# A change to a kernel

A Trainium2 kernel in raw Bass for eight cores. Each change is traced through the code before it is run; then its result is given, and at the end why.

## The inputs

From the reference program:

~~~python
kernel_name = 'mk_xattn_seq_d2_seqx_r8_250fe8'
~~~

The reference program's inputs, by name, type and shape, before any split over the cores:

~~~text
x: float32 [4, 256, 256]
ctx_2048: float32 [4, 256, 256]
mask_Bx1xSxS2_ff0: float32 [4, 1, 256, 256]
L0_xattn_ln1_scale: float32 [256]
L0_xattn_ln1_offset: float32 [256]
L0_xattn_wq1: float32 [256, 2048]
L0_xattn_bq1: float32 [2048]
L0_xattn_wk1: float32 [256, 2048]
L0_xattn_bk1: float32 [2048]
L0_xattn_wv1: float32 [256, 2048]
L0_xattn_bv1: float32 [2048]
L0_xattn_wo1: float32 [2048, 256]
L0_xattn_bo1: float32 [256]
L0_xattn_bias_k1: float32 [1, 1, 16, 128]
L0_xattn_bias_v1: float32 [1, 1, 16, 128]
L0_xattn_ln2_scale: float32 [256]
L0_xattn_ln2_offset: float32 [256]
L0_xattn_wq2: float32 [256, 2048]
L0_xattn_bq2: float32 [2048]
L0_xattn_wk2: float32 [256, 2048]
L0_xattn_bk2: float32 [2048]
L0_xattn_wv2: float32 [256, 2048]
L0_xattn_bv2: float32 [2048]
L0_xattn_wo2: float32 [2048, 256]
L0_xattn_bo2: float32 [256]
L0_xattn_bias_k2: float32 [1, 1, 16, 128]
L0_xattn_bias_v2: float32 [1, 1, 16, 128]
L0_xattn_ln_mlp_scale: float32 [256]
L0_xattn_ln_mlp_offset: float32 [256]
L0_xattn_w_fc1: float32 [256, 1024]
L0_xattn_b_fc1: float32 [1024]
L0_xattn_w_fc2: float32 [1024, 256]
L0_xattn_b_fc2: float32 [256]
L1_xattn_Wq: float32 [256, 256]
L1_xattn_bq: float32 [256]
L1_xattn_Wk: float32 [256, 64]
L1_xattn_bk: float32 [64]
L1_xattn_Wv: float32 [256, 64]
L1_xattn_bv: float32 [64]
L1_xattn_Wo: float32 [256, 256]
L1_xattn_bo: float32 [256]
L1_xattn_gamma: float32 [256]
L1_xattn_beta: float32 [256]
~~~

## The kernel

This version passes the check below. Parts that the changes do not touch are left out, as marked.

~~~python
from contextlib import ExitStack
import concourse.bass as bass
from concourse import mybir
F32 = mybir.dt.float32
F32R = mybir.dt.float32r
ALU = mybir.AluOpType
ACT = mybir.ActivationFunctionType
AX = mybir.AxisListType
NCORES = 8
P = 128
B, S, D = 4, 256, 256
Q = B * S // NCORES
HALVES = S // Q
KC = D // P
TC = S // P
LN_EPS, L1_EPS = 1e-5, 1e-6
H, K = 16, 128
LAYERS = 2
HG = 2
NG = H // HG
GC = HG * K
GROUPS = LAYERS * NG
LAST = GROUPS - 1
T1 = S + 1
TP = S + 2
NKV = 2 * KC * GC
NPKV = NKV + 2 * GC
NQ, NO = KC * GC, HG * D
RAW_KV, SPLIT_KV = 3, 3
RAW_QO, SPLIT_QO = 3, 2
RING = NG
C_LS, C_LO, C_BK, C_LK, C_LV = H, H + KC, H + 2 * KC, 2 * H + 2 * KC, 3 * H + 2 * KC
NSCALED = H + 2 * KC
NCOL = 4 * H + 2 * KC
KVH, GR, HD = 8, 4, 8
NH = KVH * GR
REP = 4
BIG = 3.0e38
NPR = 3
F = 1024
FC = F // P
C_MLP = LAYERS * NCOL
C_B1 = C_MLP + 2 * KC
C_GQ = C_B1 + FC
NCOLS = C_GQ + KVH
R_BO, R_B2, R_L1BO, R_GAMMA, R_BETA, R_BKV = 0, 2 * D, 3 * D, 4 * D, 5 * D, 6 * D
KVW = 2 * KVH * HD
NROWS = R_BKV + KVW
NGW = KC * D + KC * KVW + GR * D
VW = 2 * KVH * HD
def key_value_jobs(G):
    if G == 0:
        return [("V", 1)], [], [], [], []
    if G < NG - 1:
        return [("K", G + 1), ("V", G + 1)], [], [], [], []
    if G == NG - 1:
        return [("K", 8), ("V", 8)], [("K", 9)], [("V", 9), ("K", 10), ("V", 10)], [("K", 11)], [("V", 11)]
    order = [("K", 12), ("V", 12), ("K", 13), ("V", 13), ("K", 14), ("K", 15), ("V", 14), ("V", 15)]
    return [order[G - NG]], [], [], [], []
def early_splits(G):
    if G < NG:
        return [G + 3]
    return {8: [13], 10: [14], 11: [15]}.get(G, [])
LATE_SPLITS = [11, 12]
def build(nc, x_d, ctx_d, wkv_d, wq_d, wo_d, cols_d, rows_d, mask_d, ident_d, w1_d, w2_d, gw_d, gmask_d, out_d):
    with ExitStack() as es:
        def sb(name, shape, dt=F32):
            return es.enter_context(nc.sbuf_tensor(name, shape, dt))
        def sbs(name, n, shape, dt=F32):
            return [sb(f"{name}{i}", shape, dt) for i in range(n)]
        def bank(name, shape):
            return es.enter_context(nc.psum_tensor(name, shape, F32))
        def sem(name):
            return es.enter_context(nc.semaphore(name))
        def sems(name, n):
            return [sem(f"{name}{i}") for i in range(n)]
        x, xb = sb("x", [P, D]), sb("xb", [P, D])
        ident, cols, rows = sb("ident", [P, P]), sb("cols", [P, NCOLS]), sb("rows", [P, NROWS])
# ... lines 79 to 88 left out
        gw = sb("gw", [P, NGW])
        keys_hi, keys_lo = sb("keys_hi", [P, RING * HG, TP], F32R), sb("keys_lo", [P, RING * HG, TP], F32R)
        lk = sb("lk", [P, LAYERS * H])
        values = sb("values", [P, RING, TC, GC])
        hT = sb("hT", [P, KC, Q])
        Qh, Ql = sbs("Qh", 2, [P, HG, Q], F32R), sbs("Ql", 2, [P, HG, Q], F32R)
        prob = sb("prob", [P, HG, T1])
        PT = sbs("PT", 2, [P, HG, TC, Q])
# ... lines 97 to 102 left out
        kvn, kn_hi = sb("kvn", [P, TC, KVW]), sb("kn_hi", [P, TC, KVH * HD], F32R)
        kn_lo = sb("kn_lo", [P, TC, KVH * HD])
        Kr = sb("Kr", [P, KVH, S])
        KP = sbs("KP", 4, [P, GR, S], F32R) + [
            w[:, :].rearrange("p (g t) -> p g t", g=GR) for i in (1, 2) for w in (wkvh[i], wkvl[i])]
        Kx = sb("Kx", [P, TC, KVH, REP * GR * HD])
        W4 = sb("W4", [P, KC, KVH, REP, GR * HD])
        QT = sb("QT", [P, KVH, Q], F32R)
        gnmax = sb("gnmax", [P, KVH, GR])
        gsum, grsum, table_use = sb("gsum", [P, KVH, GR]), sb("grsum", [P, KVH, GR]), sb("table_use", [P, 1])
        NPT = TC * GR * Q
        key_space = [k[:, :, :].rearrange("p h t -> p (h t)") for k in (keys_hi, keys_lo)]
        gPTh, gPTl = ([space[:, i * NPT:(i + 1) * NPT] for i in range(2)] for space in key_space)
        Vp = [space[:, 2 * NPT:2 * NPT + KVH * (VW + HD)] for space in key_space]
        scale_rows = prob[:, :, :].rearrange("p h t -> p (h t)")[:, 0:GR * VW].rearrange(
            "p (g r k d) -> p g r k d", g=GR, r=2, k=KVH)
        out_scale, Og = (pt[:, :, :, :].rearrange("p h t q -> p (h t q)") for pt in PT)
        w1 = wkv_ring[:, 0:KC * F].rearrange("p (k f) -> p k f", k=KC)
        w2 = wkv_ring[:, KC * F:KC * F + FC * D].rearrange("p (f d) -> p f d", f=FC)
        gprob = [wqo_ring[:, i * GR * S:(i + 1) * GR * S].rearrange("p (g t) -> p g t", g=GR) for i in range(NPR)]
# ... lines 123 to 125 left out
        Qb, Ob = bank("Qb", [P, 512]), bank("Ob", [P, 512])
        Sb = [bank(f"Sb{i}", [P, 512]) for i in range(2)]
        PTb, Wb = bank("PTb", [P, HG, TC, Q]), bank("Wb", [P, 512])
# ... lines 129 to 145 left out
        q_done, q_hi, q_lo, scored, max_done = (sem(n) for n in ("q_done", "q_hi", "q_lo", "scored", "max_done"))
# ... lines 147 to 151 left out
        gkv_done, kvn_ready, kn_hi_done, kn_lo_done = (
            sem(n) for n in ("gkv_done", "kvn_ready", "kn_hi_done", "kn_lo_done"))
        kx_ready, kx_turned, kr_out, kp_ready = (sem(n) for n in ("kx_ready", "kx_turned", "kr_out", "kp_ready"))
        vp_zeroed, vp_hi, vp_ready = sem("vp_zeroed"), sem("vp_hi"), sem("vp_ready")
        bq_scaled, w4_ready, xT_done, xT_out = sem("bq_scaled"), sem("w4_ready"), sem("xT_done"), sem("xT_out")
        table_used = sem("table_used")
        gq_done, gq_hi, gq_lo = sem("gq_done"), sem("gq_hi"), sem("gq_lo")
        g_scored, g_masked, g_exp, g_turned = sem("g_scored"), sem("g_masked"), sem("g_exp"), sem("g_turned")
        gpt_hi, gpt_lo, g_pv, g_rsum = sem("gpt_hi"), sem("gpt_lo"), sem("g_pv"), sem("g_rsum")
        scale_spread, scale_turned, scale_out = sem("scale_spread"), sem("scale_turned"), sem("scale_out")
        og_ready, last_done = sem("og_ready"), sem("last_done")
        centered, shifted, stored = sem("centered"), sem("shifted"), sem("stored")
        block = es.enter_context(nc.Block())
        def col(layer, c, n=1):
            return cols[:, layer * NCOL + c:layer * NCOL + c + n]
        def landed(J):
            return wkv_in[J % RAW_KV], (J // RAW_KV + (1 if J % RAW_KV else 0)) * 16
        def wk_at(w, kc, h):
            return w[:, kc * GC + h * K:kc * GC + (h + 1) * K]
        def wv_at(w, kc):
            return w[:, KC * GC + kc * GC:KC * GC + (kc + 1) * GC]
        def over_columns(col_ap, n, width):
            return col_ap.rearrange("p (n o) -> p n o", o=1).to_broadcast([P, n, width])
        gq_w = gw[:, 0:KC * D].rearrange("p (k c) -> p k c", k=KC)
        gkv_w = gw[:, KC * D:KC * (D + KVW)].rearrange("p (k c) -> p k c", k=KC)
        go_w = gw[:, KC * (D + KVW):].rearrange("p (g c) -> p g c", g=GR)
        def own_places(t, part):
            return Vp[t].rearrange("p (h c) -> p h c", c=VW + HD)[:, :, part * KVH * HD:part * KVH * HD + HD]
        def query_place(k):
            return [(Wb, 0, 1), (PTb_flat, 0, 2), (Qb, 0, 3), (Qb, 1, 3)][k] if k < 4 else (Ob, k - 4, 4)
        def grouped_scores(k, half):
            if k % 2 == 0:
                return Sb[half]
            return (Kb, Vb)[half][:, :, :].rearrange("p a b -> p (a b)")
        def grouped_turned(t):
            return (PTb[:, :, :, :].rearrange("p a b q -> p (a b) q"), Wb[:, :].rearrange("p (a q) -> p a q", q=Q))[t]
        @block.sync
        def _(sp):
            def load_wkv(J):
                if J == RAW_KV:
                    sp.wait_ge(k_done, 1)
                    sp.wait_ge(v_done, 1)
                elif J > RAW_KV:
                    sp.wait_ge(wkv_lo, J - RAW_KV)
                if J >= RAW_KV:
                    sp.wait_ge(vrow_ready, J - RAW_KV + 1)
                sp.dma_start(wkv[J % RAW_KV], wkv_d[J]).then_inc(wkv_in[J % RAW_KV], 16)
            def load_wq(G):
                if G >= RAW_QO:
                    sp.wait_ge(q_done, G - RAW_QO + 1)
                sp.dma_start(wq[G % RAW_QO], wq_d[G]).then_inc(wq_in[G % RAW_QO], 16)
            def load_wo(G):
                if G >= RAW_QO:
                    sp.wait_ge(wo_lo, G - RAW_QO + 1)
                sp.dma_start(wo[G % RAW_QO], wo_d[G]).then_inc(wo_in[G % RAW_QO], 16)
            half = KC * GC
            sp.dma_start(cT[:, :, :], ctx_d).then_inc(ctx_in, 16)
            sp.dma_start(wkv[0][:, 0:half], wkv_d[0][:, 0:half]).then_inc(wk0_in, 16)
            sp.dma_start(ident[:, :], ident_d).then_inc(ident_in, 16)
            sp.dma_start(cols[:, :], cols_d).then_inc(cols_in, 16)
            sp.dma_start(wkv[0][:, half:NKV], wkv_d[0][:, half:NKV]).then_inc(wv0_in, 16)
            load_wq(0)
            load_wkv(1)
            sp.dma_start(wkv[0][:, NKV:NPKV], wkv_d[0][:, NKV:NPKV]).then_inc(row0_in, 16)
            load_wq(1)
            load_wo(0)
            load_wkv(2)
            load_wkv(3)
            load_wq(2)
            load_wo(1)
            load_wo(2)
            sp.dma_start(gmask[:, :], gmask_d).then_inc(gmask_in, 16)
            sp.dma_start(rows[:, :], rows_d).then_inc(rows_in, 16)
            for J in range(RAW_KV + 1, 12):
                load_wkv(J)
                load_wq(J - 1)
                if J >= RAW_QO + 2:
                    load_wo(J - 2)
            sp.dma_start(gw[:, :], gw_d).then_inc(gw_in, 16)
            load_wkv(12)
            load_wo(10)
            load_wq(11)
            for J in range(13, GROUPS):
                load_wkv(J)
            sp.dma_start(mask[:, :], mask_d).then_inc(mask_in, 16)
            for J in range(12, GROUPS):
                load_wo(J - 1)
                load_wq(J)
            load_wo(LAST)
            sp.wait_ge(wkv_lo, LAST)
            sp.wait_ge(vrow_ready, GROUPS)
            sp.dma_start(w1, w1_d).then_inc(w1_in, 16)
            sp.dma_start(w2, w2_d).then_inc(w2_in, 16)
            sp.wait_ge(shifted, 1)
            sp.dma_start(out_d, y).then_inc(stored, 16)
            sp.wait_ge(stored, 16)
        @block.gpsimd
        def _(pool):
            pool.dma_start(x[:, :], x_d).then_inc(x_in, 16)
            pool.memset(minus_half[:, :], -0.5).then_inc(rstd_step, 1)
            def value_row(J):
                raw = wkv[J % RAW_KV]
                if J:
                    pool.wait_ge(*landed(J))
                if J >= SPLIT_KV:
                    pool.wait_ge(v_out, J - SPLIT_KV + 1)
                pool.tensor_tensor(vrow[J % SPLIT_KV][:, :], raw[:, NKV:NKV + GC], raw[:, NKV + GC:NPKV],
                                   ALU.subtract).then_inc(vrow_ready, 1)
            def split_wkv(J):
                i = J % SPLIT_KV
                pool.wait_ge(wkv_hi, J)
                pool.wait_ge(wkv_lo, J - 1)
                pool.tensor_tensor(wkvl[i][:, :], wkv[J % RAW_KV][:, 0:NKV], wkvh[i][:, :].bitcast(F32),
                                   ALU.subtract).then_inc(wkv_lo, 1)
                value_row(J)
            def learned_keys(layer):
                if layer:
                    pool.wait_ge(scored, NG)
                col2 = over_columns(lk[:, layer * H:(layer + 1) * H], H, 2)
                pool.tensor_copy(keys_hi[:, :, S:TP], col2).then_inc(lk_hi, 1)
                pool.wait_ge(lk_hi, layer + 1)
                pool.tensor_tensor(keys_lo[:, :, S:TP], col2, keys_hi[:, :, S:TP].bitcast(F32),
                                   ALU.subtract).then_inc(lk_ready, 1)
            def deviation(n, eps):
                pool.wait_ge(var_ready, n + 1)
                pool.tensor_scalar(rstd[:, :], mv[:, 1:2], eps, None, ALU.add).then_inc(rstd_step, 1)
                pool.wait_ge(rstd_step, n + 2)
                pool.tensor_tensor(rstd[:, :], rstd[:, :], minus_half[:, :], ALU.pow).then_inc(rstd_ready, 1)
            def residual(n, row):
                pool.wait_ge(rows_in, 16)
                pool.wait_ge(x_in, 16)
                if n:
                    pool.wait_ge(x_new, n)
                pool.tensor_tensor(xb[:, :], x[:, :], rows[:, row:row + D], ALU.add).then_inc(xb_ready, 1)
            def grouped_keys():
                pool.wait_ge(kvn_ready, 1)
                pool.tensor_copy(kn_hi[:, :, :], kvn[:, :, 0:KVH * HD]).then_inc(kn_hi_done, 1)
                pool.wait_ge(kn_hi_done, 1)
                pool.tensor_tensor(kn_lo[:, :, :], kvn[:, :, 0:KVH * HD], kn_hi[:, :, :].bitcast(F32),
                                   ALU.subtract).then_inc(kn_lo_done, 1)
                pool.wait_ge(kn_lo_done, 1)
                for t in range(TC):
# ... lines 294 to 296 left out
                        out = Kx[:, t, :, r * GR * HD:(r + 1) * GR * HD].rearrange("p h (g d) -> p h g d", d=HD)
                        pool.tensor_copy(out, src).then_inc(kx_ready, 1)
            def grouped_values():
                pool.wait_ge(scored, GROUPS)
                for t in range(TC):
                    pool.memset(Vp[t].bitcast(F32), 0.0).then_inc(vp_zeroed, 1)
                pool.wait_ge(vp_zeroed, TC)
                values_of = [kvn[:, t, KVH * HD:KVW].rearrange("p (h d) -> p h d", d=HD) for t in range(TC)]
                for t in range(TC):
                    pool.tensor_copy(own_places(t, 0), values_of[t]).then_inc(vp_hi, 1)
                pool.wait_ge(vp_hi, TC)
                for t in range(TC):
                    pool.tensor_tensor(own_places(t, 1), values_of[t], own_places(t, 0).bitcast(F32),
                                       ALU.subtract).then_inc(vp_ready, 1)
            def key_blocks(k):
                pool.wait_ge(kr_out, k // 2 + 1)
                if k >= 4:
                    pool.wait_ge(k_done, 15)
                    pool.wait_ge(v_done, 15)
                rows_k = Kr[:, k, :].rearrange("p (o t) -> p o t", o=1).to_broadcast([P, GR, S])
                head = gmask[:, :].rearrange("p (g o) -> p g o", o=1).to_broadcast([P, GR, S])
                pool.tensor_tensor(KP[k][:, :, :], rows_k, head, ALU.mult).then_inc(kp_ready, 1)
            deviation(0, LN_EPS)
            pool.wait_ge(cols_in, 16)
            for layer in range(LAYERS):
                pool.tensor_tensor(lk[:, layer * H:(layer + 1) * H], col(layer, C_LK, H), col(layer, C_BK, H),
                                   ALU.subtract).then_inc(lk_step, 1)
            pool.wait_ge(lk_step, LAYERS)
            learned_keys(0)
# ... lines 326 to 346 left out
            for kc in range(KC):
                pool.tensor_copy(W4[:, kc, :, :, :], gq_w[:, kc, :].rearrange("p (k o c) -> p k o c", k=KVH, o=1)
                                 .to_broadcast([P, KVH, REP, GR * HD])).then_inc(w4_ready, 1)
            grouped_values()
            deviation(2, LN_EPS)
# ... lines 352 to 354 left out
            residual(3, R_L1BO)
            for k in range(4, KVH):
                key_blocks(k)
            pool.wait_ge(g_rsum, 1)
            for part in range(2):
                pool.tensor_copy(scale_rows[:, :, part, :, :], grsum[:, :, :].rearrange("p k (g o) -> p g k o", o=1)
                                 .to_broadcast([P, GR, KVH, HD])).then_inc(scale_spread, 1)
            deviation(3, L1_EPS)
        @block.scalar
        def _(act):
            def key_hi(J):
                act.wait_ge(k_done, J + 1)
                if J >= RING:
                    act.wait_ge(scored, J - RING + 1)
                i = J % RING * HG
                act.activation(keys_hi[:, i:i + HG, 0:S], Kb[:, :, :], ACT.Copy).then_inc(k_hi, 1)
            def weights_hi(J):
                act.wait_ge(*landed(J))
                if J > SPLIT_KV:
                    act.wait_ge(k_done, J - SPLIT_KV + 1)
                    act.wait_ge(v_done, J - SPLIT_KV + 1)
                act.activation(wkvh[J % SPLIT_KV][:, :], wkv[J % RAW_KV][:, 0:NKV], ACT.Copy).then_inc(wkv_hi, 1)
            def output_weights_hi(G):
                act.wait_ge(wo_in[G % RAW_QO], (G // RAW_QO + 1) * 16)
                if G >= SPLIT_QO:
                    act.wait_ge(wo_done, G - SPLIT_QO + 1)
                act.activation(woh[G % SPLIT_QO][:, :], wo[G % RAW_QO],
                               ACT.Copy).then_inc(wo_hi, 1)
            def query_hi(G):
                layer, g = divmod(G, NG)
                act.wait_ge(q_done, G + 1)
                if G >= 2:
                    act.wait_ge(scored, G - 1)
                for h in range(HG):
                    ins = act.activation(Qh[G % 2][:, h, :], Qb[:, h * Q:(h + 1) * Q], ACT.Identity,
                                         bias=col(layer, g * HG + h))
                ins.then_inc(q_hi, 1)
            def output_hi(G):
                layer, g = divmod(G, NG)
                act.wait_ge(pv_done, G + 1)
                if G >= 2:
                    act.wait_ge(wo_done, G - 1)
                for h in range(HG):
                    out = Of[:, h, :] if G == LAST else Oh[G % 2][:, h, :]
                    ins = act.activation(out, Ob[:, h * Q:(h + 1) * Q], ACT.Identity,
                                         bias=col(layer, C_LV + g * HG + h))
                ins.then_inc(o_hi, 1)
            def exps(G):
                act.wait_ge(max_done, G + 1)
                act.wait_ge(p_turned, G)
                for h in range(HG):
                    act.activation(prob[:, h, :], Sb[h][:, 0:T1], ACT.Exp, bias=nmax[:, h:h + 1],
                                   accum_out=sums[:, h:h + 1]).then_inc(exp_done, 1)
            def turned_out(G):
                act.wait_ge(p_turned, G + 1)
                if G >= 2:
                    act.wait_ge(pv_done, G - 1)
                act.activation(PT[G % 2][:, :, :, :], PTb[:, :, :, :], ACT.Copy).then_inc(pt_out, 1)
            def h_turned(n, scale, offset):
                act.wait_ge(xn_turned, n + 1)
                act.activation(hT[:, 0, :], Qb[:, 0:Q], ACT.Identity, scale=cols[:, scale:scale + 1],
                               bias=cols[:, offset:offset + 1]).then_inc(h_out, 1)
# ... lines 417 to 425 left out
            def grouped_keys_out(n):
                act.wait_ge(kx_turned, n + 1)
                act.activation(Kr[:, 2 * n:2 * n + 2, :], (Kb, Vb)[n % 2][:, :, :], ACT.Copy).then_inc(kr_out, 1)
# ... lines 429 to 456 left out
            for f in range(FC):
                act.wait_ge(hid_done, f // 4 + 1)
                act.activation(gel[:, f, :], (Kb, Vb)[f // 4][:, :, :].rearrange("p a b -> p (a b)")
                               [:, f % 4 * Q:(f % 4 + 1) * Q], ACT.Gelu,
                               bias=cols[:, C_B1 + f:C_B1 + f + 1]).then_inc(gelu_done, 1)
            act.activation(table_use[:, :], ident[:, 0:1], ACT.Exp).then_inc(table_used, 1)
            act.wait_ge(xT_done, 1)
            act.activation(hT[:, 0, :], Qb[:, 0:Q], ACT.Copy, scale=HD ** -0.5).then_inc(xT_out, 1)
            act.wait_ge(bq_scaled, 1)
            def grouped_query_hi(k):
                bank_k, i, n = query_place(k)
                act.wait_ge(gq_done, n)
                act.activation(QT[:, k, :], bank_k[:, i * Q:(i + 1) * Q], ACT.Identity,
                               bias=cols[:, C_GQ + k:C_GQ + k + 1]).then_inc(gq_hi, 1)
            for k in range(4):
                grouped_query_hi(k)
            def grouped_exps(k):
                for g in range(GR):
                    act.wait_ge(g_masked, 2 * k + g // 2 + 1)
                    ins = act.activation(gprob[k % NPR][:, g, :], gprob[k % NPR][:, g, :], ACT.Exp, scale=-1.0,
                                         bias=gnmax[:, k, g:g + 1], accum_out=gsum[:, k, g:g + 1])
                ins.then_inc(g_exp, 1)
            for k in range(KVH + 1):
                if k < KVH:
                    grouped_exps(k)
                if k == 0:
                    for j in range(4, KVH):
                        grouped_query_hi(j)
                if k:
                    for t in range(TC):
                        act.wait_ge(g_turned, TC * (k - 1) + t + 1)
                        if k >= 3:
                            act.wait_ge(g_pv, k - 2)
                        act.activation(gPTh[(k - 1) % 2][:, t * GR * Q:(t + 1) * GR * Q].rearrange("p (g q) -> p g q", q=Q),
                                       grouped_turned(t), ACT.Copy).then_inc(gpt_hi, 1)
            act.wait_ge(scale_turned, 1)
            act.activation(out_scale, Sb[0][:, :], ACT.Copy).then_inc(scale_out, 1)
        @block.vector
        def _(dve):
            def value_out(J):
                dve.wait_ge(v_done, J + 1)
                dve.wait_ge(vrow_ready, J + 1)
                if J >= RING:
                    dve.wait_ge(pv_done, J - RING + 1)
                row = vrow[J % SPLIT_KV][:, :].rearrange("p (o c) -> p o c", o=1).to_broadcast([P, TC, GC])
                dve.tensor_tensor(values[:, J % RING, :, :], Vb[:, :, :], row, ALU.add).then_inc(v_out, 1)
            def row_max(G):
                dve.wait_ge(scored, G + 1)
                dve.wait_ge(exp_done, HG * G)
                for h in range(HG):
                    ins = dve.tensor_reduce(nmax[:, h:h + 1], Sb[h][:, 0:T1], AX.X, ALU.max, negate=True)
                ins.then_inc(max_done, 1)
            def normalize(G):
                dve.wait_ge(exp_done, HG * (G + 1))
                dve.reciprocal(rsum[:, :], sums[:, :]).then_inc(rsum_done, 1)
                dve.wait_ge(rsum_done, G + 1)
                for h in range(HG):
                    ins = dve.tensor_scalar(prob[:, h, 0:S], prob[:, h, 0:S], rsum[:, h:h + 1], None, ALU.mult)
                ins.then_inc(normed, 1)
            def key_lo(J):
                dve.wait_ge(k_hi, J + 1)
                i = J % RING * HG
                dve.tensor_tensor(keys_lo[:, i:i + HG, 0:S], Kb[:, :, :], keys_hi[:, i:i + HG, 0:S].bitcast(F32),
                                  ALU.subtract).then_inc(k_lo, 1)
            def query_lo(G):
                layer, g = divmod(G, NG)
                dve.wait_ge(q_hi, G + 1)
                for h in range(HG):
                    ins = dve.scalar_tensor_tensor(
                        out=Ql[G % 2][:, h, :], in0=Qb[:, h * Q:(h + 1) * Q], scalar=col(layer, g * HG + h),
                        in1=Qh[G % 2][:, h, :].bitcast(F32), op0=ALU.add, op1=ALU.subtract)
                ins.then_inc(q_lo, 1)
            def output_lo(G):
                layer, g = divmod(G, NG)
                dve.wait_ge(o_hi, G + 1)
                for h in range(HG):
                    ins = dve.scalar_tensor_tensor(
                        out=Ol[G % 2][:, h, :], in0=Ob[:, h * Q:(h + 1) * Q], scalar=col(layer, C_LV + g * HG + h),
                        in1=Oh[G % 2][:, h, :].bitcast(F32), op0=ALU.add, op1=ALU.subtract)
                ins.then_inc(o_lo, 1)
            def output_weights_lo(G):
                dve.wait_ge(wo_hi, G + 1)
                dve.tensor_tensor(wol[G % SPLIT_QO][:, :], wo[G % RAW_QO],
                                  woh[G % SPLIT_QO][:, :].bitcast(F32), ALU.subtract).then_inc(wo_lo, 1)
            def moments(n):
                dve.bn_stats(stats[:, :], x[:, :]).then_inc(ln_step, 1)
                dve.wait_ge(ln_step, n + 1)
                dve.bn_aggr(mv[:, :], stats[:, :]).then_inc(var_ready, 1)
            def normal(n):
                dve.wait_ge(rstd_ready, n + 1)
                dve.tensor_scalar(xn[:, :], x[:, :], mv[:, 0:1], rstd[:, :], ALU.subtract,
                                  ALU.mult).then_inc(xn_ready, 1)
            def h_turned_half(n, scale, offset):
                dve.wait_ge(xn_turned, n + 1)
                dve.tensor_scalar(hT[:, 1, :], Ob[:, 0:Q], cols[:, scale + 1:scale + 2], cols[:, offset + 1:offset + 2],
                                  ALU.mult, ALU.add).then_inc(h_out1, 1)
            def add_residual(n, psum):
                dve.wait_ge(xb_ready, n)
                dve.tensor_tensor(x[:, :], psum, xb[:, :], ALU.add).then_inc(x_new, 1)
                dve.wait_ge(x_new, n)
# ... lines 557 to 575 left out
            for G in range(GROUPS):
# ... lines 577 to 591 left out
                if G == NG:
                    dve.wait_ge(gkv_done, 1)
                    dve.wait_ge(rows_in, 16)
                    row = rows[:, R_BKV:NROWS].rearrange("p (o c) -> p o c", o=1).to_broadcast([P, TC, KVW])
                    dve.tensor_tensor(kvn[:, :, :], Vb[:, :, 0:KVW], row, ALU.add).then_inc(kvn_ready, 1)
                if G % NG == NG - 1:
                    n = G // NG + 1
# ... lines 599 to 622 left out
            dve.wait_ge(xT_done, 1)
            dve.tensor_scalar(hT[:, 1, :], Ob[:, 0:Q], HD ** -0.5, None, ALU.mult).then_inc(xT_out1, 1)
            def grouped_query_lo(k):
                bank_k, i, n = query_place(k)
                dve.wait_ge(gq_hi, sum(query_place(j)[2] <= n for j in range(KVH)))
                lower = slice(P // 2, P)
                dve.scalar_tensor_tensor(
                    out=QT[lower, k, :], in0=bank_k[lower, i * Q:(i + 1) * Q], scalar=cols[lower, C_GQ + k:C_GQ + k + 1],
                    in1=QT[lower, k, :].bitcast(F32), op0=ALU.add, op1=ALU.subtract).then_inc(gq_lo, 1)
            for k in range(2):
                grouped_query_lo(k)
            dve.wait_ge(mask_in, 16)
            def mask_and_max(k):
                for half in range(2):
                    dve.wait_ge(g_scored, 2 * k + half + 1)
                    if k >= NPR:
                        dve.wait_ge(g_turned, 2 * (k - NPR) + 2)
                    for g in range(2 * half, 2 * half + 2):
                        ins = dve.tensor_tensor_reduce(
                            out=gprob[k % NPR][:, g, :], in0=grouped_scores(k, half)[:, g % 2 * S:(g % 2 + 1) * S],
                            in1=mask[:, :], scale=-1.0, scalar=BIG, op0=ALU.add, op1=ALU.min,
                            accum_out=gnmax[:, k, g:g + 1])
                    ins.then_inc(g_masked, 1)
            def turned_lo(k):
                for t in range(TC):
                    dve.wait_ge(gpt_hi, TC * k + t + 1)
                    part = slice(t * GR * Q, (t + 1) * GR * Q)
                    dve.tensor_tensor(gPTl[k % 2][:, part].rearrange("p (g q) -> p g q", q=Q), grouped_turned(t),
                                      gPTh[k % 2][:, part].bitcast(F32).rearrange("p (g q) -> p g q", q=Q),
                                      ALU.subtract).then_inc(gpt_lo, 1)
            mask_and_max(0)
            for k in range(2, 4):
                grouped_query_lo(k)
            mask_and_max(1)
            for k in range(KVH):
                if k + 2 < KVH:
                    mask_and_max(k + 2)
                if k == 0:
                    for j in range(4, KVH):
                        grouped_query_lo(j)
                if k == KVH - 2:
                    dve.wait_ge(g_exp, KVH)
                    dve.reciprocal(grsum[:, :, :], gsum[:, :, :]).then_inc(g_rsum, 1)
                turned_lo(k)
            dve.wait_ge(g_pv, KVH)
            dve.wait_ge(scale_out, 1)
            dve.tensor_tensor(Og, Ob[:, :], out_scale, ALU.mult).then_inc(og_ready, 1)
            dve.wait_ge(last_done, 1)
            add_residual(4, Wb[:, 0:D])
            moments(3)
            dve.wait_ge(var_ready, 4)
            dve.scalar_tensor_tensor(out=y, in0=x[:, :], scalar=mv[:, 0:1], in1=rows[:, R_GAMMA:R_GAMMA + D],
                                     op0=ALU.subtract, op1=ALU.mult).then_inc(centered, 1)
            dve.wait_ge(centered, 1)
            dve.wait_ge(rstd_ready, 4)
            dve.scalar_tensor_tensor(out=y, in0=y, scalar=rstd[:, :], in1=rows[:, R_BETA:R_BETA + D],
                                     op0=ALU.mult, op1=ALU.add).then_inc(shifted, 1)
        @block.tensor
        def _(pe):
            def three(out, w, m, first, final):
                (w_hi, w_lo), (m_hi, m_lo) = w, m
                pe.matmul(out, w_lo, m_hi, start=first, stop=False)
                pe.matmul(out, w_hi, m_lo, start=False, stop=False)
                return pe.matmul(out, w_hi, m_hi, start=False, stop=final)
# ... lines 687 to 702 left out
            def key_job(J):
                i = J % SPLIT_KV
                pe.wait_ge(wkv_lo, J)
                pe.wait_ge(k_lo, J)
                for h in range(HG):
                    for kc in range(KC):
                        ins = three(Kb[:, h, :], [wk_at(w[i], kc, h) for w in (wkvh, wkvl)],
                                    [c[:, kc, :] for c in (cTh, cTl)], kc == 0, kc == KC - 1)
                ins.then_inc(k_done, 1)
            def value_job(J):
                i = J % SPLIT_KV
                pe.wait_ge(wkv_lo, J)
                pe.wait_ge(v_out, J)
                for t in range(TC):
                    for kc in range(KC):
                        ins = three(Vb[:, t, :], [c[:, kc, t * P:(t + 1) * P] for c in (cTh, cTl)],
                                    [wv_at(w[i], kc) for w in (wkvh, wkvl)], kc == 0, kc == KC - 1)
                ins.then_inc(v_done, 1)
            def jobs(which):
                for kind, J in which:
                    (key_job if kind == "K" else value_job)(J)
            def query(G):
                pe.wait_ge(wq_in[G % RAW_QO], (G // RAW_QO + 1) * 16)
                if G >= 1:
                    pe.wait_ge(q_lo, G)
                for h in range(HG):
                    for kc in range(KC):
                        ins = pe.matmul(Qb[:, h * Q:(h + 1) * Q], wk_at(wq[G % RAW_QO], kc, h), hT[:, kc, :],
                                        start=(kc == 0), stop=(kc == KC - 1))
                ins.then_inc(q_done, 1)
            def scores(G):
                pe.wait_ge(q_lo, G + 1)
                pe.wait_ge(k_lo, G + 1)
                pe.wait_ge(lk_ready, G // NG + 1)
                if G >= 1:
                    pe.wait_ge(exp_done, HG * G)
                for h in range(HG):
                    ins = three(Sb[h][:, 0:TP], [q[G % 2][:, h, :] for q in (Qh, Ql)],
                                [k[:, G % RING * HG + h, :] for k in (keys_hi, keys_lo)], True, True)
                ins.then_inc(scored, 1)
            def turn_probs(G):
                pe.wait_ge(normed, G + 1)
                if G >= 1:
                    pe.wait_ge(pt_out, G)
                for h in range(HG):
                    for t in range(TC):
                        ins = pe.transpose(PTb[:, h, t, :], prob[:, h, t * P:(t + 1) * P], ident[:, :])
                ins.then_inc(p_turned, 1)
            def sum_values(G):
                pe.wait_ge(pt_out, G + 1)
                pe.wait_ge(v_out, G + 1)
                if G >= 1:
                    pe.wait_ge(o_lo, G)
                for h in range(HG):
                    for t in range(TC):
                        ins = pe.matmul(Ob[:, h * Q:(h + 1) * Q], values[:, G % RING, t, h * K:(h + 1) * K],
                                        PT[G % 2][:, h, t, :], start=(t == 0), stop=(t == TC - 1))
                ins.then_inc(pv_done, 1)
# ... lines 761 to 777 left out
            def turn_rows(src, done):
                for kc, out in enumerate((Qb, Ob)):
                    ins = pe.transpose(out[:, 0:Q], src[:, kc * P:(kc + 1) * P], ident[:, :])
                ins.then_inc(done, 1)
            def turn_x(n):
                pe.wait_ge(xn_ready, n + 1)
                turn_rows(xn, xn_turned)
# ... lines 785 to 845 left out
            pe.wait_ge(w1_in, 16)
            pe.wait_ge(q_lo, GROUPS)
            turn_x(2)
            pe.wait_ge(h_out, 3)
# ... lines 850 to 867 left out
            pe.wait_ge(w4_ready, KC)
            def grouped_query(k):
                bank_k, i, n = query_place(k)
                for kc in range(KC):
                    ins = pe.matmul(bank_k[:, i * Q:(i + 1) * Q], W4[:, kc, k, :, :].rearrange("p r c -> p (r c)"),
                                    hT[:, kc, :], start=(kc == 0), stop=(kc == KC - 1))
                if k == KVH - 1 or query_place(k + 1)[2] > n:
                    ins.then_inc(gq_done, 1)
            for k in range(4):
                grouped_query(k)
            def grouped_score(k):
                if k >= 2:
                    pe.wait_ge(g_masked, 2 * (k - 1))
                pe.wait_ge(kp_ready, k + 1)
                pe.wait_ge(gq_lo, k + 1)
                for half in range(2):
                    out = grouped_scores(k, half)
                    pe.matmul(out[:, :], QT[:, k, :], KP[k][:, 2 * half:2 * half + 2, :].rearrange("p g t -> p (g t)"),
                              start=True, stop=True).then_inc(g_scored, 1)
            grouped_score(0)
            grouped_score(1)
            for k in range(4, KVH):
                grouped_query(k)
            def grouped_turn(k):
                pe.wait_ge(g_exp, k + 1)
                for t in range(TC):
                    if k:
                        pe.wait_ge(gpt_lo, TC * (k - 1) + t + 1)
                    for g in range(GR):
                        ins = pe.transpose(grouped_turned(t)[:, g, :], gprob[k % NPR][:, g, t * P:(t + 1) * P],
                                           ident[:, :])
                    ins.then_inc(g_turned, 1)
            def grouped_sums(k):
                for t in range(TC):
                    pe.wait_ge(gpt_lo, TC * k + t + 1)
                    for part in (gPTh, gPTl):
                        ins = pe.matmul(Ob[:, :], Vp[t][:, k * VW:(k + 1) * VW],
                                        part[k % 2][:, t * GR * Q:(t + 1) * GR * Q],
                                        start=(k == 0 and t == 0 and part is gPTh),
                                        stop=(k == KVH - 1 and t == TC - 1 and part is gPTl))
                ins.then_inc(g_pv, 1)
            for k in range(KVH):
                if k + 2 < KVH:
                    grouped_score(k + 2)
                grouped_turn(k)
                if k == 1:
                    pe.wait_ge(gq_lo, KVH)
                    pe.wait_ge(vp_ready, TC)
                if k:
                    grouped_sums(k - 1)
            pe.wait_ge(g_masked, 2 * KVH)
            pe.wait_ge(scale_spread, 2)
            for g in range(GR):
                ins = pe.transpose(Sb[0][:, g * Q:(g + 1) * Q], scale_rows[:, g, :, :, :].rearrange("p r k d -> p (r k d)"),
                                   ident[:, :])
            ins.then_inc(scale_turned, 1)
            grouped_sums(KVH - 1)
            pe.wait_ge(og_ready, 1)
            for g in range(GR):
                ins = pe.matmul(Wb[:, 0:D], Og[:, g * Q:(g + 1) * Q], go_w[:, g, :], start=(g == 0), stop=(g == GR - 1))
            ins.then_inc(last_done, 1)
def kernel(**inputs):
    import numpy as np
    import concourse.bacc as bacc
    from concourse.bass_utils import run_bass_kernel_spmd as run
    def f(name):
        return np.ascontiguousarray(inputs[name])
    def feature_major(w):
        return w.reshape(KC, P, -1).transpose(1, 0, 2)
    def rows(v):
        return np.broadcast_to(v.reshape(1, -1), (P, v.size))
    wkv, wq, wo, cols = [], [], [], []
    for i in (1, 2):
        L = "L0_xattn_"
# ... lines 942 to 951 left out
    cols += [f("L0_xattn_ln_mlp_scale").reshape(KC, P).T, f("L0_xattn_ln_mlp_offset").reshape(KC, P).T,
             f("L0_xattn_b_fc1").reshape(FC, P).T,
             np.tile(f("L1_xattn_bq").reshape(KVH, GR * HD).T, (REP, 1))]
# ... lines 955 to 957 left out
    shared = {
# ... lines 959 to 964 left out
        "w1": feature_major(f("L0_xattn_w_fc1")),
        "w2": f("L0_xattn_w_fc2").reshape(FC, P, D).transpose(1, 0, 2),
        "gw": np.concatenate([feature_major(f("L1_xattn_Wq")).reshape(P, -1), kv_w.reshape(P, -1),
                              np.tile(f("L1_xattn_Wo").reshape(KVH, GR, HD, D).transpose(0, 2, 1, 3)
                                      .reshape(KVH * HD, -1), (2, 1))], 1),
        "gmask": (np.arange(P)[:, None] // HD % GR == np.arange(GR)).astype(np.float32),
    }
    shared = {n: np.ascontiguousarray(a) for n, a in shared.items()}
    per_core = []
    for core in range(NCORES):
# ... lines 975 to 983 left out
    args = [nc.dram_tensor(n + "_dram", {**shared, **per_core[0]}[n].shape, F32, kind="ExternalInput").ap()
            for n in order]
    out = nc.dram_tensor("out_dram", (Q, D), F32, kind="ExternalOutput").ap()
# ... lines 987 to 991 left out
~~~

## The check

Each version is built for the chip and then run in the instruction-level simulator with its race detector on. The run must end, and the outputs must be finite and agree with the reference within bounds. A version can fail by a data race, a semaphore race, a deadlock, NaN or inf, wrong values, a read of memory that it has not written, or a refusal by the build. The simulator fills memory that was never written with NaN and refuses most reads of bytes that still belong to an earlier tile.

## Change 1, to the kernel above

~~~diff
--- before.py
+++ after.py
@@ -46,8 +46,10 @@
 R_BO, R_B2, R_L1BO, R_GAMMA, R_BETA, R_BKV = 0, 2 * D, 3 * D, 4 * D, 5 * D, 6 * D
 KVW = 2 * KVH * HD
 NROWS = R_BKV + KVW
-NGW = KC * D + KC * KVW + GR * D
-VW = 2 * KVH * HD
+NA = 2
+K4 = KVH // NA
+VC = K4 * HD
+NGW = KC * D + KC * KVW + NA * D
 def key_value_jobs(G):
     if G == 0:
         return [("V", 1)], [], [], [], []
@@ -108,15 +110,16 @@
         Kx = sb("Kx", [P, TC, KVH, REP * GR * HD])
         W4 = sb("W4", [P, KC, KVH, REP, GR * HD])
         QT = sb("QT", [P, KVH, Q], F32R)
+        Vz = sbs("Vz", TC, [P, KVH * VC + VC])
         gnmax = sb("gnmax", [P, KVH, GR])
         gsum, grsum, table_use = sb("gsum", [P, KVH, GR]), sb("grsum", [P, KVH, GR]), sb("table_use", [P, 1])
         NPT = TC * GR * Q
-        key_space = [k[:, :, :].rearrange("p h t -> p (h t)") for k in (keys_hi, keys_lo)]
-        gPTh, gPTl = ([space[:, i * NPT:(i + 1) * NPT] for i in range(2)] for space in key_space)
-        Vp = [space[:, 2 * NPT:2 * NPT + KVH * (VW + HD)] for space in key_space]
-        scale_rows = prob[:, :, :].rearrange("p h t -> p (h t)")[:, 0:GR * VW].rearrange(
-            "p (g r k d) -> p g r k d", g=GR, r=2, k=KVH)
-        out_scale, Og = (pt[:, :, :, :].rearrange("p h t q -> p (h t q)") for pt in PT)
+        values_flat = values[:, :, :, :].rearrange("p j t c -> p (j t c)")
+        gPT = [values_flat[:, (i + 1) * NPT:(i + 2) * NPT].rearrange("p (t c) -> p t c", t=TC) for i in range(2)]
+        scale_rows = prob[:, :, :].rearrange("p h t -> p (h t)")[:, 0:NA * P].rearrange(
+            "p (a g k d) -> p a g k d", a=NA, g=GR, k=K4)
+        out_scale, Og = (pt[:, :, :, :].rearrange("p h t q -> p (h t q)")[:, 0:NA * Q].rearrange(
+            "p (a q) -> p a q", a=NA) for pt in PT)
         w1 = wkv_ring[:, 0:KC * F].rearrange("p (k f) -> p k f", k=KC)
         w2 = wkv_ring[:, KC * F:KC * F + FC * D].rearrange("p (f d) -> p f d", f=FC)
         gprob = [wqo_ring[:, i * GR * S:(i + 1) * GR * S].rearrange("p (g t) -> p g t", g=GR) for i in range(NPR)]
@@ -152,12 +155,12 @@
         gkv_done, kvn_ready, kn_hi_done, kn_lo_done = (
             sem(n) for n in ("gkv_done", "kvn_ready", "kn_hi_done", "kn_lo_done"))
         kx_ready, kx_turned, kr_out, kp_ready = (sem(n) for n in ("kx_ready", "kx_turned", "kr_out", "kp_ready"))
-        vp_zeroed, vp_hi, vp_ready = sem("vp_zeroed"), sem("vp_hi"), sem("vp_ready")
+        vz_zeroed, vz_ready = sem("vz_zeroed"), sem("vz_ready")
         bq_scaled, w4_ready, xT_done, xT_out = sem("bq_scaled"), sem("w4_ready"), sem("xT_done"), sem("xT_out")
         table_used = sem("table_used")
         gq_done, gq_hi, gq_lo = sem("gq_done"), sem("gq_hi"), sem("gq_lo")
         g_scored, g_masked, g_exp, g_turned = sem("g_scored"), sem("g_masked"), sem("g_exp"), sem("g_turned")
-        gpt_hi, gpt_lo, g_pv, g_rsum = sem("gpt_hi"), sem("gpt_lo"), sem("g_pv"), sem("g_rsum")
+        gpt_out, g_pv, g_rsum = sems("gpt_out", TC), sem("g_pv"), sem("g_rsum")
         scale_spread, scale_turned, scale_out = sem("scale_spread"), sem("scale_turned"), sem("scale_out")
         og_ready, last_done = sem("og_ready"), sem("last_done")
         centered, shifted, stored = sem("centered"), sem("shifted"), sem("stored")
@@ -174,9 +177,12 @@
             return col_ap.rearrange("p (n o) -> p n o", o=1).to_broadcast([P, n, width])
         gq_w = gw[:, 0:KC * D].rearrange("p (k c) -> p k c", k=KC)
         gkv_w = gw[:, KC * D:KC * (D + KVW)].rearrange("p (k c) -> p k c", k=KC)
-        go_w = gw[:, KC * (D + KVW):].rearrange("p (g c) -> p g c", g=GR)
-        def own_places(t, part):
-            return Vp[t].rearrange("p (h c) -> p h c", c=VW + HD)[:, :, part * KVH * HD:part * KVH * HD + HD]
+        go_w = gw[:, KC * (D + KVW):].rearrange("p (a c) -> p a c", a=NA)
+        def own_places(t, a):
+            start = a * K4 * VC
+            return Vz[t][:, start:start + K4 * (VC + HD)].rearrange("p (k c) -> p k c", c=VC + HD)[:, :, 0:HD]
+        def grouped_sum_bank(a):
+            return (Ob, Qb)[a]
         def query_place(k):
             return [(Wb, 0, 1), (PTb_flat, 0, 2), (Qb, 0, 3), (Qb, 1, 3)][k] if k < 4 else (Ob, k - 4, 4)
         def grouped_scores(k, half):
@@ -297,17 +303,13 @@
                         out = Kx[:, t, :, r * GR * HD:(r + 1) * GR * HD].rearrange("p h (g d) -> p h g d", d=HD)
                         pool.tensor_copy(out, src).then_inc(kx_ready, 1)
             def grouped_values():
-                pool.wait_ge(scored, GROUPS)
                 for t in range(TC):
-                    pool.memset(Vp[t].bitcast(F32), 0.0).then_inc(vp_zeroed, 1)
-                pool.wait_ge(vp_zeroed, TC)
-                values_of = [kvn[:, t, KVH * HD:KVW].rearrange("p (h d) -> p h d", d=HD) for t in range(TC)]
+                    pool.memset(Vz[t][:, :], 0.0).then_inc(vz_zeroed, 1)
+                pool.wait_ge(vz_zeroed, TC)
                 for t in range(TC):
-                    pool.tensor_copy(own_places(t, 0), values_of[t]).then_inc(vp_hi, 1)
-                pool.wait_ge(vp_hi, TC)
-                for t in range(TC):
-                    pool.tensor_tensor(own_places(t, 1), values_of[t], own_places(t, 0).bitcast(F32),
-                                       ALU.subtract).then_inc(vp_ready, 1)
+                    v = kvn[:, t, KVH * HD:KVW].rearrange("p (h d) -> p h d", d=HD)
+                    for a in range(NA):
+                        pool.tensor_copy(own_places(t, a), v[:, a * K4:(a + 1) * K4, :]).then_inc(vz_ready, 1)
             def key_blocks(k):
                 pool.wait_ge(kr_out, k // 2 + 1)
                 if k >= 4:
@@ -355,10 +357,11 @@
             residual(3, R_L1BO)
             for k in range(4, KVH):
                 key_blocks(k)
-            pool.wait_ge(g_rsum, 1)
-            for part in range(2):
-                pool.tensor_copy(scale_rows[:, :, part, :, :], grsum[:, :, :].rearrange("p k (g o) -> p g k o", o=1)
-                                 .to_broadcast([P, GR, KVH, HD])).then_inc(scale_spread, 1)
+            for a in range(NA):
+                pool.wait_ge(g_rsum, a + 1)
+                pool.tensor_copy(scale_rows[:, a, :, :, :], grsum[:, a * K4:(a + 1) * K4, :]
+                                 .rearrange("p k (g o) -> p g k o", o=1)
+                                 .to_broadcast([P, GR, K4, HD])).then_inc(scale_spread, 1)
             deviation(3, L1_EPS)
         @block.scalar
         def _(act):
@@ -476,6 +479,12 @@
                     ins = act.activation(gprob[k % NPR][:, g, :], gprob[k % NPR][:, g, :], ACT.Exp, scale=-1.0,
                                          bias=gnmax[:, k, g:g + 1], accum_out=gsum[:, k, g:g + 1])
                 ins.then_inc(g_exp, 1)
+            def grouped_out(k):
+                act.wait_ge(g_turned, TC * k + 1)
+                if k >= 2:
+                    act.wait_ge(g_pv, k - 1)
+                act.activation(gPT[k % 2][:, 0, :].rearrange("p (g q) -> p g q", q=Q), grouped_turned(0),
+                               ACT.Copy).then_inc(gpt_out[0], 1)
             for k in range(KVH + 1):
                 if k < KVH:
                     grouped_exps(k)
@@ -483,14 +492,9 @@
                     for j in range(4, KVH):
                         grouped_query_hi(j)
                 if k:
-                    for t in range(TC):
-                        act.wait_ge(g_turned, TC * (k - 1) + t + 1)
-                        if k >= 3:
-                            act.wait_ge(g_pv, k - 2)
-                        act.activation(gPTh[(k - 1) % 2][:, t * GR * Q:(t + 1) * GR * Q].rearrange("p (g q) -> p g q", q=Q),
-                                       grouped_turned(t), ACT.Copy).then_inc(gpt_hi, 1)
+                    grouped_out(k - 1)
             act.wait_ge(scale_turned, 1)
-            act.activation(out_scale, Sb[0][:, :], ACT.Copy).then_inc(scale_out, 1)
+            act.activation(out_scale, Sb[0][:, 0:NA * Q].rearrange("p (a q) -> p a q", a=NA), ACT.Copy).then_inc(scale_out, 1)
         @block.vector
         def _(dve):
             def value_out(J):
@@ -643,13 +647,20 @@
                             in1=mask[:, :], scale=-1.0, scalar=BIG, op0=ALU.add, op1=ALU.min,
                             accum_out=gnmax[:, k, g:g + 1])
                     ins.then_inc(g_masked, 1)
-            def turned_lo(k):
-                for t in range(TC):
-                    dve.wait_ge(gpt_hi, TC * k + t + 1)
-                    part = slice(t * GR * Q, (t + 1) * GR * Q)
-                    dve.tensor_tensor(gPTl[k % 2][:, part].rearrange("p (g q) -> p g q", q=Q), grouped_turned(t),
-                                      gPTh[k % 2][:, part].bitcast(F32).rearrange("p (g q) -> p g q", q=Q),
-                                      ALU.subtract).then_inc(gpt_lo, 1)
+            def grouped_out(k):
+                dve.wait_ge(g_turned, TC * k + 2)
+                if k >= 2:
+                    dve.wait_ge(g_pv, k - 1)
+                dve.tensor_copy(gPT[k % 2][:, 1, :].rearrange("p (g q) -> p g q", q=Q),
+                                grouped_turned(1)).then_inc(gpt_out[1], 1)
+            def grouped_reciprocals(a):
+                dve.wait_ge(g_exp, (a + 1) * K4)
+                dve.reciprocal(grsum[:, a * K4:(a + 1) * K4, :], gsum[:, a * K4:(a + 1) * K4, :]).then_inc(g_rsum, 1)
+            def grouped_scaled(a):
+                dve.wait_ge(g_pv, (a + 1) * K4)
+                dve.wait_ge(scale_out, 1)
+                dve.tensor_tensor(Og[:, a, :], grouped_sum_bank(a)[:, 0:Q], out_scale[:, a, :],
+                                  ALU.mult).then_inc(og_ready, 1)
             mask_and_max(0)
             for k in range(2, 4):
                 grouped_query_lo(k)
@@ -660,15 +671,15 @@
                 if k == 0:
                     for j in range(4, KVH):
                         grouped_query_lo(j)
-                if k == KVH - 2:
-                    dve.wait_ge(g_exp, KVH)
-                    dve.reciprocal(grsum[:, :, :], gsum[:, :, :]).then_inc(g_rsum, 1)
-                turned_lo(k)
-            dve.wait_ge(g_pv, KVH)
-            dve.wait_ge(scale_out, 1)
-            dve.tensor_tensor(Og, Ob[:, :], out_scale, ALU.mult).then_inc(og_ready, 1)
+                if k == K4:
+                    grouped_reciprocals(0)
+                if k == KVH - 1:
+                    grouped_reciprocals(1)
+                grouped_out(k)
+            for a in range(NA):
+                grouped_scaled(a)
             dve.wait_ge(last_done, 1)
-            add_residual(4, Wb[:, 0:D])
+            add_residual(4, Sb[1][:, 0:D])
             moments(3)
             dve.wait_ge(var_ready, 4)
             dve.scalar_tensor_tensor(out=y, in0=x[:, :], scalar=mv[:, 0:1], in1=rows[:, R_GAMMA:R_GAMMA + D],
@@ -873,8 +884,6 @@
                                     hT[:, kc, :], start=(kc == 0), stop=(kc == KC - 1))
                 if k == KVH - 1 or query_place(k + 1)[2] > n:
                     ins.then_inc(gq_done, 1)
-            for k in range(4):
-                grouped_query(k)
             def grouped_score(k):
                 if k >= 2:
                     pe.wait_ge(g_masked, 2 * (k - 1))
@@ -884,7 +893,10 @@
                     out = grouped_scores(k, half)
                     pe.matmul(out[:, :], QT[:, k, :], KP[k][:, 2 * half:2 * half + 2, :].rearrange("p g t -> p (g t)"),
                               start=True, stop=True).then_inc(g_scored, 1)
+            for k in range(3):
+                grouped_query(k)
             grouped_score(0)
+            grouped_query(3)
             grouped_score(1)
             for k in range(4, KVH):
                 grouped_query(k)
@@ -892,39 +904,41 @@
                 pe.wait_ge(g_exp, k + 1)
                 for t in range(TC):
                     if k:
-                        pe.wait_ge(gpt_lo, TC * (k - 1) + t + 1)
+                        pe.wait_ge(gpt_out[t], k)
                     for g in range(GR):
                         ins = pe.transpose(grouped_turned(t)[:, g, :], gprob[k % NPR][:, g, t * P:(t + 1) * P],
                                            ident[:, :])
                     ins.then_inc(g_turned, 1)
             def grouped_sums(k):
+                a, j = divmod(k, K4)
                 for t in range(TC):
-                    pe.wait_ge(gpt_lo, TC * k + t + 1)
-                    for part in (gPTh, gPTl):
-                        ins = pe.matmul(Ob[:, :], Vp[t][:, k * VW:(k + 1) * VW],
-                                        part[k % 2][:, t * GR * Q:(t + 1) * GR * Q],
-                                        start=(k == 0 and t == 0 and part is gPTh),
-                                        stop=(k == KVH - 1 and t == TC - 1 and part is gPTl))
+                    pe.wait_ge(gpt_out[t], k + 1)
+                    for g in range(GR):
+                        ins = pe.matmul(grouped_sum_bank(a)[g * VC:(g + 1) * VC, 0:Q], Vz[t][:, k * VC:(k + 1) * VC],
+                                        gPT[k % 2][:, t, g * Q:(g + 1) * Q],
+                                        start=(j == 0 and t == 0), stop=(j == K4 - 1 and t == TC - 1))
                 ins.then_inc(g_pv, 1)
+            def grouped_output(a):
+                pe.wait_ge(og_ready, a + 1)
+                return pe.matmul(Sb[1][:, 0:D], Og[:, a, :], go_w[:, a, :], start=(a == 0), stop=(a == NA - 1))
             for k in range(KVH):
                 if k + 2 < KVH:
                     grouped_score(k + 2)
                 grouped_turn(k)
                 if k == 1:
                     pe.wait_ge(gq_lo, KVH)
-                    pe.wait_ge(vp_ready, TC)
+                    pe.wait_ge(vz_ready, TC * NA)
                 if k:
                     grouped_sums(k - 1)
             pe.wait_ge(g_masked, 2 * KVH)
-            pe.wait_ge(scale_spread, 2)
-            for g in range(GR):
-                ins = pe.transpose(Sb[0][:, g * Q:(g + 1) * Q], scale_rows[:, g, :, :, :].rearrange("p r k d -> p (r k d)"),
-                                   ident[:, :])
+            pe.wait_ge(scale_spread, NA)
+            for a in range(NA):
+                ins = pe.transpose(Sb[0][:, a * Q:(a + 1) * Q],
+                                   scale_rows[:, a, :, :, :].rearrange("p g k d -> p (g k d)"), ident[:, :])
             ins.then_inc(scale_turned, 1)
             grouped_sums(KVH - 1)
-            pe.wait_ge(og_ready, 1)
-            for g in range(GR):
-                ins = pe.matmul(Wb[:, 0:D], Og[:, g * Q:(g + 1) * Q], go_w[:, g, :], start=(g == 0), stop=(g == GR - 1))
+            for a in range(NA):
+                ins = grouped_output(a)
             ins.then_inc(last_done, 1)
 def kernel(**inputs):
     import numpy as np
@@ -965,8 +979,8 @@
         "w1": feature_major(f("L0_xattn_w_fc1")),
         "w2": f("L0_xattn_w_fc2").reshape(FC, P, D).transpose(1, 0, 2),
         "gw": np.concatenate([feature_major(f("L1_xattn_Wq")).reshape(P, -1), kv_w.reshape(P, -1),
-                              np.tile(f("L1_xattn_Wo").reshape(KVH, GR, HD, D).transpose(0, 2, 1, 3)
-                                      .reshape(KVH * HD, -1), (2, 1))], 1),
+                              f("L1_xattn_Wo").reshape(NA, K4, GR, HD, D).transpose(2, 1, 3, 0, 4)
+                              .reshape(P, -1)], 1),
         "gmask": (np.arange(P)[:, None] // HD % GR == np.arange(GR)).astype(np.float32),
     }
     shared = {n: np.ascontiguousarray(a) for n, a in shared.items()}
~~~

### Trace

1. The diff, hunk by hunk.
   - Constants: NA=2, K4=4, VC=32, NGW=KC*D+KC*KVW+512. VW goes.
   - Buffers: new `Vz` (two [P,288]). `gPT` lies in `values`. `scale_rows` is 256 columns of `prob`. `out_scale` and `Og` are [P,2,128] in PT[0] and PT[1].
   - Semaphores: `vz_zeroed`, `vz_ready` and a two-entry list `gpt_out` replace the vp and gpt ones.
   - Helpers: `go_w`, `own_places`, `grouped_sum_bank` (Ob, Qb).
   - Pool: `grouped_values` loses its `scored` wait. The scale spread goes by halves.
   - ACT: `grouped_out` for t=0, narrower `out_scale` copy.
   - DVE: `grouped_out` for t=1, two reciprocals, two scaled products, residual read from Sb[1].
   - PE: query 3 moves after score 0. Sums use 32-partition outputs, the scale takes two transposes, output goes to Sb[1].
   - Host: `gw` gets a regrouped Wo.

2. Shapes of Vz. `KVH * VC + VC` = 288. `own_places(t, 1)` starts at 128 and spans 4*40=160, ending at 288. Head k=4a+j is written at 128a+40j, which is 32k+8j. The window `k * VC:(k + 1) * VC` therefore holds it at offset 8j and nothing else: head 0 at 0, head 3 at 120 in window 96..128, head 7 at 248 in window 224..256. The memset zeroes the rest. The sum for (k,g) lands on partitions 32g+8j+d, and the other rows of that quadrant receive zeros.

3. Does the epilogue layout match? `scale_rows` "a g k d" turned gives row 32g+8k+d, equal to step 2. The host's `reshape(NA, K4, GR, HD, D).transpose(2, 1, 3, 0, 4)` gives rows (g,k,d) and columns (a,D), and `go_w` reads "(a c)" with a=2. Width is 512+256+512, equal to NGW. The two accumulating outputs cover all eight key heads.

4. PSUM accumulation. Are four groups in one bank safe? For k=0, t=0, matmuls g=0..3 each have `start` true and write `[g * VC:(g + 1) * VC, 0:Q]`, partitions 0, 32, 64, 96. The Trainium skill's PSUM page says that on trn2 the start flag clears bits only over the bank times the quadrants written, so each g clears its own quadrant. At t=1 and k=1..3 no start is set, so these add. k=4 (a=1, j=0) starts afresh in Qb. Stationary [128,32] gives 32 output partitions, and the TensorE page has the output's start partition at 0/32/64/96 choosing the column tile. All four use the full row span, so the different-row-tile hazard does not arise. Both operands are F32, so no rounded-producer requirement is introduced.

5. Who still owns Ob and Qb? Queries 4..7 sit in Ob, 2 and 3 in Qb. Before sums(0), PE runs `pe.wait_ge(gq_lo, KVH)`. DVE's lo waited for `gq_hi` 8, so both readers are finished with all four column ranges. Sums in Qb begin only at PE trip 5. Closed for both banks.

6. Moved query 3: can PE block? Queries 0,1,2 raise gq_done to 2; query 2 does not increment, since query 3 shares n=3. score(0) needs gq_lo 1: ACT hi(0) needs gq_done 1, DVE lo(0) needs gq_hi 1. ACT then stops at hi(2) for gq_done 3, which query(3) gives after score(0). DVE lo(1) needs gq_hi 2, reached, then mask(0) needs only g_scored 1 and 2. score(0) is followed by query(3) without another wait. No cycle. Query 3 writes Qb while query 2 is still unread, so no engine collides there.

7. gPT memory. NPT=1024; a values slot holds 512, so gPT[0] is slots 2 and 3, gPT[1] slots 4 and 5, ending at 3072 of 4096. Could group 10..13 readers still be pending? ACT's first write waits g_turned 1, raised by PE after its sum_values matmuls in order; the TensorE page states that matmuls complete in program order. DVE's write waits g_turned 2. Any alias of these slots in the unprinted declarations cannot be judged.

8. The turn/copy ring. turn(k) waits `gpt_out[t]` at k, thus copy k-1 of that bank is complete: PTb read by ACT only, Wb by DVE only. gPT[k%2] reuse: copy 2 waits g_pv 1, sums(0); copy 7 waits g_pv 6, sums(5). sums(k) waits gpt_out[0] and gpt_out[1] at k+1. Each of these two semaphores has one incrementing engine, so neither count can be met by the other's copy.

9. Do the waits cycle?
   - First trip: score(2) needs g_masked 2, turn(0) needs g_exp 1, both from mask(0) and exps(0). turn(0) overwrites query places Wb and PTb, but score(1) already waited gq_lo 2.
   - Middle, k=4: DVE does mask(6), which needs g_turned 8 (turn 3) and score(6). reciprocals(0) needs g_exp 4, and ACT reaches exps(3) after out(1). out(4) needs turn(4) and g_pv 3, sums(2), issued at PE trip 3.
   - Last: DVE at k=7 waits g_exp 8. mask(7) was done at k=5. ACT must pass out(5), needing g_turned 11 and g_pv 4; sums(3) ran at PE trip 4. exps(7) follows, then out(6), turn(7) and out(7). It ends.

10. Removed `pool.wait_ge(scored, GROUPS)`. It guarded the key buffers. Vz is a dedicated allocation, so its memset needs no such guard. Copies wait `vz_zeroed` 2; they read kvn, for which Pool waited `kvn_ready` in grouped_keys. Four copies reach `vz_ready` 4 = TC*NA, before sums(0). Later Pool users: key_blocks 4..7 have k_done and v_done 15, and scale_rows in `prob` waits g_rsum, which follows g_exp and hence the last turn of the old probabilities. A dependant among the unprinted Pool lines cannot be seen.

11. Epilogue order. PE waits g_masked 16 before overwriting Sb[0] and Sb[1]; score 7 used Kb and Vb. scale_spread 2 covers both halves, each behind g_rsum a+1. ACT copies Sb[0] while PE writes Qb, different banks. DVE scaled(0) waits g_pv 4 and scale_out, reading Ob while PE may still be in Qb. scaled(1) waits g_pv 8. output(0) waits og_ready 1 and writes Sb[1] while DVE reads Qb; output(1) waits og_ready 2. The residual waits last_done. Each product has one PSUM input and one SBUF input, and Pool touches SBUF only.

12. Space and names: Vz adds 2304 bytes per partition, gw gives back 2048, a net 256 bytes, with no total to form. Every printed use of VW, Vp, gPTh, gPTl, gpt_hi and gpt_lo is replaced.

13. Forecast. No printed line fails. The riskiest access is the four interleaved start groups at partitions 0, 32, 64 and 96 of one bank. The quadrant-wise clear and `start=(j == 0 and t == 0)` close it, while `pe.wait_ge(gq_lo, KVH)` frees the banks first. What remains is the unprinted aliases and the builder's view of narrow fp32 outputs. A pass is expected.

Verdict before the run: it passes the check (chance of passing: 87 in 100).

### Result

The version passed the check. It also gave the right result on a Trainium2 chip.

## Why change 1 passed

A near version failed with a data race:

~~~text
PsumBankConflict: PSUM bank conflict (core 0): Activation READ(Sb0) and the earlier PE WRITE(Sb0) both use PSUM bank 4, partitions 0-31, and nothing orders them: the earlier instruction is PE instruction #954 and engine Activation is only synchronized with PE instructions through #953.
Prior Instruction I-2718 :  PE Matmult wait:S[scale_spread]>=2 out=[dt.float32@Sb0_set+128:[[512, 128], [1, 128]]] in=[dt.float32@ident_set:[[128, 128], [1, 128]], dt.float32@prob_set+128:[[514, 128], [1, 128]]] start_tensor_calc=True stop_tensor_calc=True is_transpose=True tile_size=(128, 128) tile_position=(0, 0)  update:S[scale_turned]++1
[cut]
~~~

From that version to this one (the hunks that bear on the fault; 2 others are left out):

~~~diff
--- before.py
+++ after.py
@@ -486,7 +486,4 @@
                 act.activation(gPT[k % 2][:, 0, :].rearrange("p (g q) -> p g q", q=Q), grouped_turned(0),
                                ACT.Copy).then_inc(gpt_out[0], 1)
-            def scale_copied(a):
-                act.wait_ge(scale_turned, a + 1)
-                act.activation(out_scale[:, a, :], Sb[0][:, a * Q:(a + 1) * Q], ACT.Copy).then_inc(scale_out, 1)
             for k in range(KVH + 1):
                 if k < KVH:
@@ -497,6 +494,6 @@
                 if k:
                     grouped_out(k - 1)
-            for a in range(NA):
-                scale_copied(a)
+            act.wait_ge(scale_turned, 1)
+            act.activation(out_scale, Sb[0][:, 0:NA * Q].rearrange("p (a q) -> p a q", a=NA), ACT.Copy).then_inc(scale_out, 1)
         @block.vector
         def _(dve):
@@ -662,5 +659,5 @@
             def grouped_scaled(a):
                 dve.wait_ge(g_pv, (a + 1) * K4)
-                dve.wait_ge(scale_out, a + 1)
+                dve.wait_ge(scale_out, 1)
                 dve.tensor_tensor(Og[:, a, :], grouped_sum_bank(a)[:, 0:Q], out_scale[:, a, :],
                                   ALU.mult).then_inc(og_ready, 1)
@@ -921,9 +919,4 @@
                                         start=(j == 0 and t == 0), stop=(j == K4 - 1 and t == TC - 1))
                 ins.then_inc(g_pv, 1)
-            def turn_scale(a):
-                pe.wait_ge(scale_spread, a + 1)
-                pe.transpose(Sb[0][:, a * Q:(a + 1) * Q],
-                             scale_rows[:, a, :, :, :].rearrange("p g k d -> p (g k d)"),
-                             ident[:, :]).then_inc(scale_turned, 1)
             def grouped_output(a):
                 pe.wait_ge(og_ready, a + 1)
@@ -939,6 +932,9 @@
                     grouped_sums(k - 1)
             pe.wait_ge(g_masked, 2 * KVH)
+            pe.wait_ge(scale_spread, NA)
             for a in range(NA):
-                turn_scale(a)
+                ins = pe.transpose(Sb[0][:, a * Q:(a + 1) * Q],
+                                   scale_rows[:, a, :, :, :].rearrange("p g k d -> p (g k d)"), ident[:, :])
+            ins.then_inc(scale_turned, 1)
             grouped_sums(KVH - 1)
             for a in range(NA):
~~~

The near version broke at the scale hand-over through `Sb[0]`. Two transposes, for a=0 and a=1, write different columns of that one bank, and ACT reads it back.

The passing code leaves the loop before `ins.then_inc(scale_turned, 1)`, so only the second transpose increments. `act.wait_ge(scale_turned, 1)` therefore stands behind both, since the Trainium skill says matmuls complete in program order. After them PE's next writes go to Qb.

The near version put the increment on each transpose in `turn_scale(a)`, and `scale_copied(0)` waited only for 1. ACT could then read columns 0 to 127 while the transpose to `Sb0_set+128` still wrote. The message names that write as PE #954, with ACT synchronized only through #953, which is likely the a=0 transpose.

The columns are disjoint. The rule that decides is the PSUM page's: guard by bank × quadrant, not by address. The message applies it to bank 4, partitions 0-31. The page reports measured collisions for such pairs on trn2; no chip run of the near version is shown.

The sums are safe too: `start` clears per quadrant, and `pe.wait_ge(gq_lo, KVH)` frees Ob and Qb first.

The trace in hindsight. The forecast was right. Steps 4 and 5 decided it, with 8 and 9 for the ring. Step 11 reached the near fault's place but missed its guard: it cites `scale_spread` 2, `g_masked` 16 and "different banks", never that `scale_turned` rises once, after the second transpose. `scale_spread` was waited for in the near version too.

Step 6 is false in "needs only g_scored 1 and 2": between lo(1) and mask(0) DVE also waits `mask_in` 16. The load has no dependence on PE's moved query, so the finding stands.

Step 10 rests on the left-out call of `grouped_keys`; step 7 leaves aliases of `values` open. The clean run settles, for the simulator, the doubts about aliases and narrow outputs; the chip run gave right values.

To carry over. When several PE writes to one PSUM bank and quadrant are handed to another engine by a PE increment, check that the counted increment comes from the last of them, from a later PE matmul or transpose, or from an explicit drain behind them, even where each reader takes other columns.
